# A change to a kernel

A Trainium2 kernel in raw Bass. Each change is traced through the code before it is run; then its result is given, and at the end why.

## The inputs

The reference program's inputs, by name, type and shape:

~~~text
x: float32 [128, 64, 128]
adj: float32 [64, 64]
L0_gnn_W1: float32 [128, 128]
L0_gnn_b1: float32 [128]
L0_gnn_W2: float32 [128, 128]
L0_gnn_b2: float32 [128]
L0_ffn_Wg: float32 [128, 8]
L0_ffn_bg: float32 [8]
L0_ffn_W1: float32 [8, 128, 512]
L0_ffn_b1: float32 [8, 512]
L0_ffn_W2: float32 [8, 512, 128]
L0_ffn_b2: float32 [8, 128]
L1_gnn_Wg0: float32 [128, 128]
L1_gnn_bg0: float32 [128]
L1_gnn_Wg1: float32 [128, 128]
L1_gnn_bg1: float32 [128]
L1_gnn_Wih: float32 [4, 512, 128]
L1_gnn_Whh: float32 [4, 512, 128]
L1_gnn_bih: float32 [4, 512]
L1_gnn_bhh: float32 [4, 512]
L1_ffn_W1: float32 [128, 512]
L1_ffn_b1: float32 [512]
L1_ffn_Wg: float32 [512, 8]
L1_ffn_bg: float32 [8]
L1_ffn_Wd: float32 [8, 512, 128]
L1_ffn_bd: float32 [8, 128]
~~~

## The kernel

This version passes the check below. Parts that the changes do not touch are left out, as marked.

~~~python
from contextlib import ExitStack
import concourse.bass as bass
from concourse import mybir
F32 = mybir.dt.float32
I32 = mybir.dt.int32
BF16 = mybir.dt.bfloat16
ALU = mybir.AluOpType
ACT = mybir.ActivationFunctionType
AX = mybir.AxisListType
ds = bass.ds
P = 128
N = 64
D = 128
B = 128
TILES = B * N // P
GT = 4
GROUPS = TILES // GT
GC = GT * P
# ... lines 19 to 24 left out
FETCHES = GT
# ... lines 26 to 66 left out
def sweep(eng, step, last=GROUPS):
# ... lines 68 to 78 left out
def spectrum(nc, k, sem, A, loads, x_tok):
    with ExitStack() as own:
        def sb(name, shape, dtype=F32):
            return own.enter_context(nc.sbuf_tensor("h_" + name, shape, dtype))
# ... lines 83 to 91 left out
        s2, nrm, rnrm, t, sg, nsg, ic, ntau, xc, yc, ntyc, mc, h2, K = (
            col(n) for n in "s2 nrm rnrm t sg nsg ic ntau xc yc ntyc mc h2 K".split())
# ... lines 94 to 115 left out
        ps, ident, ones, BDU, BDUT, BDAT = k.ps, k.ident, k.ones, k.BDU, k.BDUT, k.BDAT
# ... lines 117 to 128 left out
        def _(sp):
            for h in range(2):
                sp.dma_start(A[:, h * N:(h + 1) * N], loads["adj"]).then_inc(s_adj, 16)
            for q in range(4):
                r = slice(q * TILES // 4, (q + 1) * TILES // 4)
# ... lines 134 to 142 left out
        def _(pool):
            pool.memset(ident[:, :], 0.0).then_inc(s_pool, 1)
            pool.memset(pivot[:, :], 0.0).then_inc(s_pool, 1)
            consts = [pool.memset(ones[:, :], 1.0), pool.memset(BDU[:, :], 0.0), pool.memset(BDUT[:, :], 0.0), pool.memset(BDAT[:, :], 0.0),
# ... lines 147 to 170 left out
        def _(act):
            act.wait_ge(s_turned, 1)
            act.wait_ge(s_const, CONSTS)
            act.activation(BDAT[0:N, 0:N], ps[0][0:N, 0:N], ACT.Copy).then_inc(s_turned_sb, 1)
            act.activation(BDAT[N:P, N:P], ps[0][N:P, 0:N], ACT.Copy).then_inc(s_turned_sb, 1)
            act.wait_ge(s_rowsum, 1)
            act.activation(k.adjsum[:, :].rearrange("p (r t) -> p r t", t=N),
# ... lines 178 to 180 left out
            for i in range(STEPS):
                r = slice(i + 1, N)
# ... lines 183 to 200 left out
            for turn in range(PASSES):
                for c in range(len(LEAVES) - 1):
                    r = slice(LEAVES[c] + (c > 0), LEAVES[c + 1] + 1)
# ... lines 204 to 208 left out
        def _(pe):
# ... lines 210 to 216 left out
            pe.matmul(ps[6][0:1, 0:N], ones[0:N, 0:1], BDAT[0:N, 0:N], start=True, stop=True).then_inc(s_rowsum, 1)
# ... lines 218 to 220 left out
            for i in range(STEPS):
                r = slice(i + 1, N)
# ... lines 223 to 275 left out
        def _(dve):
# ... lines 277 to 303 left out
            for r, o in ((slice(0, N), slice(N, P)), (slice(N, P), slice(0, N))):
# ... lines 305 to 316 left out
            def reflect(i):
                r, rest, at = slice(i + 1, N), slice(i + 2, N), slice(i + 1, i + 2)
# ... lines 319 to 334 left out
                got_h2 = link.put(dot(dve, junk_h[:, r], y[:, r], q[:, r], h2))
                dve.wait_ge(s_scaled, i + 1)
                link.need(got_h2)
                stt(out=x[:, rest], in0=ny[:, rest], scalar=h2, in1=q[:, rest],
                    op0=ALU.mult, op1=ALU.add).then_inc(s_row, 1)
                dve.wait_ge(s_ym, i + 1)
                got_K = link.put(tt_(K, h2, ps[2][:, at], ALU.subtract))
# ... lines 342 to 373 left out
            def counts(turn):
                link(ts_(trial[:, :], k.irow[:, 1:SECT + 1], nwidth, nlo, ALU.mult, ALU.add))
                link(ts_(minors[:, 1, :], trial[:, :], diag2[:, 0:1], None, ALU.add))
                parts = [slice(h * SECT // 2, (h + 1) * SECT // 2) for h in range(2)]
# ... lines 378 to 523 left out
            for r in (slice(0, N), slice(N, P)):
# ... lines 525 to 527 left out
def token_stats(dve, k, g, s_stats):
    for j in range(GT):
        last = dve.bn_stats(k.st6[:, ds(g * GT + j, 1), :].rearrange("p a s -> p (a s)"),
                            k.X[:, ds(g * GT + j, 1), :].rearrange("p a d -> p (a d)"))
# ... lines 532 to 552 left out
def normalize(dve, k, g, u, s_z):
    for j in range(GT):
        last = dve.tensor_scalar(k.ZB[u][:, j * P:(j + 1) * P],
                                 k.X[:, ds(g * GT + j, 1), :].rearrange("p a d -> p (a d)"),
                                 k.mean[:, ds(g * GT + j, 1)], k.rstd[:, ds(g * GT + j, 1)],
                                 ALU.subtract, ALU.mult)
    last.then_inc(s_z, 1)
def group_of(buf, g):
    return buf[:, ds(g * GT, GT), :]
# ... lines 562 to 565 left out
def layer_gnn0(nc, k, sem):
    s_std, s_std_done, s_stats = sem("a_std"), sem("a_std_done"), sem("a_stats")
    z_ready, mixed, mixed_sb = sem("a_z"), sem("a_mixed"), sem("a_mixed_sb")
    up_done, h_ready, dn_done, o_ready, back_done, added = (
        sem("a_up"), sem("a_h"), sem("a_dn"), sem("a_o"), sem("a_back"), sem("a_added"))
    MIX, UP, DN, BACK = [k.ps[0], k.ps[1]], [k.ps[2], k.ps[3]], [k.ps[4], k.ps[5]], [k.ps[6], k.ps[7]]
    with ExitStack() as own:
        O = [own.enter_context(nc.sbuf_tensor(f"a_O{u}", [P, GC], F32)) for u in range(2)]
        HT = [own.enter_context(nc.sbuf_tensor(f"a_H{u}", [P, GC], F32)) for u in range(2)]
        block = own.enter_context(nc.Block())
        @block.vector
        def _(dve):
# ... lines 578 to 580 left out
            normalize(dve, k, 0, 0, z_ready)
            def step(g, u, r):
                first = isinstance(g, int) and g == 0
                v = 1 - u
                if not first:
# ... lines 586 to 588 left out
                    dve.tensor_tensor(O[v][:, :].rearrange("p (t d) -> p t d", d=D),
                                      DN[v][:, :].rearrange("p (t d) -> p t d", d=D),
                                      k.b_g0dn[:, None, :].to_broadcast([P, GT, D]), ALU.add).then_inc(o_ready, 1)
                if not (isinstance(g, int) and g >= GROUPS - 1):
                    if not first:
                        dve.wait_ge(mixed, g)
                    normalize(dve, k, g + 1, v, z_ready)
# ... lines 596 to 603 left out
            dve.wait_ge(added, GROUPS)
            token_stats(dve, k, GROUPS - 1, s_stats)
            dve.wait_ge(s_stats, GROUPS)
        @block.scalar
        def _(act):
            norm_root(act, k, s_std, s_std_done)
            def step(g, u, r):
                if isinstance(g, int) and g == GROUPS:
                    return
                act.wait_ge(mixed, g + 1)
                if not (isinstance(g, int) and g < 2):
                    act.wait_ge(up_done, g - 1)
                act.activation(k.ZS[u][:, :], MIX[u][:, :], ACT.Copy).then_inc(mixed_sb, 1)
# ... lines 617 to 619 left out
                act.activation(HT[u][:, :], UP[u][:, :], ACT.Relu, bias=k.b_g0up[:, :]).then_inc(h_ready, 1)
            sweep(act, step)
        @block.tensor
        def _(pe):
            def step(g, u, r):
                first, end = isinstance(g, int) and g == 0, isinstance(g, int) and g == GROUPS
                v = 1 - u
                if not end:
                    pe.wait_ge(z_ready, g + 1)
                    if not (isinstance(g, int) and g < 2):
                        pe.wait_ge(mixed_sb, g - 1)
                    for j in range(GT):
                        c = slice(j * P, (j + 1) * P)
                        last = pe.matmul(MIX[u][:, c], k.ZB[u][:, c], k.BDU[:, :], start=True, stop=True)
                    last.then_inc(mixed, 1)
                if not first:
                    pe.wait_ge(h_ready, g)
                    if not (isinstance(g, int) and g < 3):
                        pe.wait_ge(o_ready, g - 2)
                    for j in range(GT):
                        c = slice(j * P, (j + 1) * P)
                        last = pe.matmul(DN[v][:, c], HT[v][:, c], k.w_g0[:, 1, :], start=True, stop=True)
                    last.then_inc(dn_done, 1)
                if not end:
                    pe.wait_ge(mixed_sb, g + 1)
                    if not (isinstance(g, int) and g < 2):
                        pe.wait_ge(h_ready, g - 1)
                    pe.matmul(UP[u][:, :], k.w_g0[:, 0, :], k.ZS[u][:, :], start=True, stop=True).then_inc(up_done, 1)
                if not first:
                    pe.wait_ge(o_ready, g)
                    if not (isinstance(g, int) and g < 3):
                        pe.wait_ge(added, g - 2)
                    pe.matmul(BACK[v][:, :], k.BDUT[:, :], O[v][:, :], start=True, stop=True).then_inc(back_done, 1)
# ... lines 653 to 662 left out
def keep_normalized(sp, k, z, z_ready, kept):
    zt = rows_of_tiles(z)
    def step(g, u, r):
        if isinstance(g, int) and g == GROUPS:
            return
        sp.wait_ge(z_ready, g + 1)
        sp.dma_start(group_of(zt, g), k.ZB[u][:, :].rearrange("p (t d) -> p t d", d=D)).then_inc(kept[u], 16)
    sweep(sp, step)
    for u in range(2):
        sp.wait_ge(kept[u], 16 * GROUPS // 2)
def gate0(nc, k, sem, z):
    s_std, s_std_done = sem("b_std"), sem("b_std_done")
    z_ready, turned, turned_sb, logits, logits_sb, s_ex, s_exd = (
# ... lines 676 to 678 left out
    TR, GA = [k.ps[0], k.ps[1]], [k.ps[2], k.ps[3]]
    with ExitStack() as own:
# ... lines 681 to 686 left out
        def _(sp):
            keep_normalized(sp, k, z, z_ready, kept)
        @block.vector
        def _(dve):
# ... lines 691 to 693 left out
            normalize(dve, k, 0, 0, z_ready)
            def step(g, u, r):
                first = isinstance(g, int) and g == 0
                v, before = 1 - u, r - 1 + u
                if not (isinstance(g, int) and g >= GROUPS - 1):
# ... lines 699 to 701 left out
                    normalize(dve, k, g + 1, v, z_ready)
                if not first:
                    dve.wait_ge(logits, g)
                    dve.tensor_tensor(group_of(k.LG, g - 1),
                                      GA[v][:, 0:GT * E].rearrange("p (t e) -> p t e", e=E),
                                      k.b_gate0[:, None, :].to_broadcast([P, GT, E]), ALU.add).then_inc(logits_sb, 1)
            sweep(dve, step)
            dve.wait_ge(logits_sb, GROUPS)
# ... lines 710 to 720 left out
        def _(act):
            norm_root(act, k, s_std, s_std_done)
            def step(g, u, r):
                if isinstance(g, int) and g == GROUPS:
# ... lines 725 to 728 left out
                act.activation(k.ZS[u][:, :], TR[u][:, :], ACT.Copy).then_inc(turned_sb, 1)
# ... lines 730 to 733 left out
        def _(pe):
            def step(g, u, r):
                first, end = isinstance(g, int) and g == 0, isinstance(g, int) and g == GROUPS
                v = 1 - u
                if not end:
                    pe.wait_ge(z_ready, g + 1)
                    if not (isinstance(g, int) and g < 2):
                        pe.wait_ge(turned_sb, g - 1)
                    for j in range(GT):
                        c = slice(j * P, (j + 1) * P)
                        last = pe.transpose(TR[u][:, c], k.ZB[u][:, c], k.ident[:, :])
                    last.then_inc(turned, 1)
                if not first:
# ... lines 747 to 749 left out
                    for j in range(GT):
                        last = pe.matmul(GA[v][:, j * E:(j + 1) * E], k.ZS[v][:, j * P:(j + 1) * P],
# ... lines 752 to 754 left out
def gate1(nc, k, sem, z):
    s_std, s_std_done, z_ready, turned, turned_sb, up, gelu, scores, scores_sb, logits, logits_sb, s_ex, s_exd = (
        sem(f"j_{n}") for n in "std std_done z turned turned_sb up gelu scores scores_sb logits logits_sb ex exd".split())
    kept = [sem(f"j_kept{u}") for u in range(2)]
    TR, UP, SC, GA = k.ps[0:2], k.ps[2:6], k.ps[6], k.ps[7]
    with ExitStack() as own:
        H = [own.enter_context(nc.sbuf_tensor(f"j_H{u}", [P, C, GC], F32)) for u in range(2)]
# ... lines 762 to 766 left out
        def _(sp):
            keep_normalized(sp, k, z, z_ready, kept)
        @block.vector
        def _(dve):
# ... lines 771 to 773 left out
            normalize(dve, k, 0, 0, z_ready)
            def step(g, u, r):
# ... lines 776 to 782 left out
                if not (isinstance(g, int) and g >= GROUPS - 1):
# ... lines 784 to 786 left out
                    normalize(dve, k, g + 1, v, z_ready)
                if not first:
                    dve.wait_ge(logits, g)
                    dve.tensor_tensor(group_of(k.LG, g - 1), GA[:, 0:GT * E].rearrange("p (t e) -> p t e", e=E),
                                      k.b_gate1[:, None, :].to_broadcast([P, GT, E]), ALU.add).then_inc(logits_sb, 1)
            sweep(dve, step)
            dve.wait_ge(logits_sb, GROUPS)
# ... lines 794 to 801 left out
        def _(act):
            norm_root(act, k, s_std, s_std_done)
            def step(g, u, r):
                if isinstance(g, int) and g == GROUPS:
                    return
                act.wait_ge(turned, g + 1)
                if not (isinstance(g, int) and g < 2):
                    act.wait_ge(up, (g - 1) * C)
                act.activation(k.ZS[u][:, :], TR[u][:, :], ACT.Copy).then_inc(turned_sb, 1)
                for c in range(C):
                    act.wait_ge(up, g * C + (c + 1))
                    if c == 0 and not (isinstance(g, int) and g < 2):
                        act.wait_ge(scores, g - 1)
                    act.activation(H[u][:, c, :], UP[c][:, :], ACT.Gelu, bias=k.b_up1[:, c:c + 1]).then_inc(gelu, 1)
# ... lines 816 to 819 left out
        def _(pe):
            def step(g, u, r):
                first, end = isinstance(g, int) and g == 0, isinstance(g, int) and g == GROUPS
                v = 1 - u
                if not end:
                    pe.wait_ge(z_ready, g + 1)
                    if not (isinstance(g, int) and g < 2):
                        pe.wait_ge(turned_sb, g - 1)
                    for j in range(GT):
                        c = slice(j * P, (j + 1) * P)
                        last = pe.transpose(TR[u][:, c], k.ZB[u][:, c], k.ident[:, :])
# ... lines 831 to 838 left out
                if not end:
                    pe.wait_ge(turned_sb, g + 1)
                    for c in range(C):
                        pe.matmul(UP[c][:, :], k.w_up1[:, c * P:(c + 1) * P], k.ZS[u][:, :],
                                  start=True, stop=True).then_inc(up, 1)
                if not first:
# ... lines 845 to 847 left out
                    for j in range(GT):
# ... lines 849 to 852 left out
def route(nc, k, sem, tag, choices, slots):
# ... lines 854 to 860 left out
    with ExitStack() as own:
        def mine(name, shape, dtype=F32):
            return own.enter_context(nc.sbuf_tensor(f"{tag}_{name}", shape, dtype))
# ... lines 864 to 946 left out
def experts(nc, k, sem, tag, z, y, slots, w_up_all, w_up, w_dn, b_up, b_dn):
    w_ready, turned, turned_sb, up, gelu, dn, y_ready, copied = (
        sem(f"{tag}_{n}") for n in "w turned turned_sb up gelu dn y copied".split())
    fetched, stored = ([sem(f"{tag}_{n}{u}") for u in range(2)] for n in ("fetched", "stored"))
    TR, UP, Y = k.ps[0:2], [k.ps[2:4], k.ps[4:6]], k.ps[6:8]
    NT, HALVES = slots // SLOT_TILE, SLOT_TILE // P
    yt = rows_of_tiles(y)
    with ExitStack() as own:
        def mine(name, shape, dtype=F32):
            return [own.enter_context(nc.sbuf_tensor(f"{tag}_{name}{u}", shape, dtype)) for u in range(2)]
        idx = [mine(f"idx{h}_", [P, 1], I32) for h in range(HALVES)]
        Z, ZT, ys = mine("Z", [P, HALVES, P]), mine("ZT", [P, SLOT_TILE]), mine("ys", [P, HALVES, D])
        H = mine("H", [P, C, SLOT_TILE])
# ... lines 960 to 978 left out
        def _(dve):
# ... lines 980 to 986 left out
            def step(t, u, r):
# ... lines 988 to 993 left out
                if not first:
                    v, before = 1 - u, r - 1 + u
                    e = dve.value_load(k.expert[0:1, ds(t - 1, 1)], min_val=0, max_val=E - 1)
                    dve.wait_ge(dn, t)
# ... lines 998 to 1004 left out
        def _(act):
# ... lines 1006 to 1008 left out
            def step(t, u, r):
# ... lines 1010 to 1013 left out
                for c in range(C):
                    if c % 2 == 0:
                        act.wait_ge(up, t * C + (c + 2))
                    if c == 0 and not (isinstance(t, int) and t < 2):
                        act.wait_ge(dn, t - 1)
                    act.activation(H[u][:, c, :], UP[u][c // 2][:, c % 2 * SLOT_TILE:(c % 2 + 1) * SLOT_TILE],
# ... lines 1020 to 1024 left out
        def _(pe):
# ... lines 1026 to 1032 left out
            def step(t, u, r):
# ... lines 1034 to 1037 left out
                if not end:
# ... lines 1039 to 1043 left out
                    for c in range(C):
                        pe.matmul(UP[u][c // 2][:, c % 2 * SLOT_TILE:(c % 2 + 1) * SLOT_TILE],
                                  (w1[u] if w_up is not None else w_up_all)[:, c * P:(c + 1) * P], ZT[u][:, :],
                                  start=True, stop=True).then_inc(up, 1)
                if not (isinstance(t, int) and t >= NT - 1):
                    turn(t + 1, v, r + u)
                if not first:
# ... lines 1051 to 1059 left out
                    last.then_inc(dn, 1)
# ... lines 1061 to 1081 left out
def combine1(nc, k, sem, y, out_tok):
# ... lines 1083 to 1085 left out
    with ExitStack() as own:
        Y = [[own.enter_context(nc.sbuf_tensor(f"v_Y{u}{f}", [P, D], F32)) for f in range(2)] for u in range(FETCHES)]
# ... lines 1088 to 1106 left out
                sp.dma_start(out_tok[:, ds(s * 2, 2), :], k.X[:, ds(s * 2, 2), :]).then_inc(s_out, 16)
            sp.wait_ge(s_out, 16 * STEPS_)
def inverse_root(dve, link, k, v, out, bits, half, t):
    link(dve.tensor_scalar(bits.bitcast(I32), v.bitcast(I32), 1, None, ALU.logical_shift_right))
    link.put(dve.tensor_scalar(half, v, -0.5, None, ALU.mult))
    link(dve.tensor_scalar(out.bitcast(I32), bits.bitcast(I32), -1.0, SEED, ALU.mult, ALU.add))
    for _ in range(3):
        link(dve.tensor_tensor(t, out, half, ALU.mult))
        link(dve.tensor_tensor(t, t, out, ALU.mult))
        link(dve.scalar_tensor_tensor(out=out, in0=t, scalar=1.5, in1=out, op0=ALU.add, op1=ALU.mult))
def gnn1(nc, k, sem, y):
    (scaled, z_ready, mixed, mixed_sb, up, h_ready, dn, o_ready, mix2, h2, used, fed, gated, cell, tanh_c, hid) = (
        sem("d_" + n) for n in
        "scaled z mixed mixed_sb up h dn o mix2 h2 used fed gated cell tanhc hid".split())
    fetched = [sem(f"d_fetched{b}") for b in range(AHEAD)]
    MIX, UP, DN, MIX2, GATE = [k.ps[0], k.ps[7]], k.ps[1], k.ps[2], k.ps[3], k.ps[4:7]
    USED = [0, 2, 3]
    with ExitStack() as own:
        def pair(name):
            return [own.enter_context(nc.sbuf_tensor(f"d_{name}{u}", [P, GC], F32)) for u in range(2)]
        Y = [[own.enter_context(nc.sbuf_tensor(f"d_Y{b}{f}", [P, D], F32)) for f in range(2)] for b in range(AHEAD)]
        O, HT, HS, gi, gg, go, cs, tcs = (pair(n) for n in "O H HS gi gg go cs tc".split())
        gates = {0: gi, 2: gg, 3: go}
        bits, half, root = (own.enter_context(nc.sbuf_tensor(f"d_{n}", [P, GT], F32)) for n in ("bits", "half", "root"))
        block = own.enter_context(nc.Block())
        @block.gpsimd
        def _(pool):
            for n in range(TILES):
                b = n % AHEAD
                if n >= AHEAD:
                    pool.wait_ge(used, n + 1 - AHEAD)
                for f in range(2):
                    pool.indirect_dma_start(Y[b][f][:, :], None, y,
                                            bass.IndirectOffsetOnAxis(ap=k.seat[f][:, n:n + 1], axis=0)
                                            ).then_inc(fetched[b], 16)
        @block.vector
        def _(dve):
            link = Chain(dve, k.ch)
            tt_, ts_, stt = dve.tensor_tensor, dve.tensor_scalar, dve.scalar_tensor_tensor
            def combine(n):
                b = n % AHEAD
                dve.wait_ge(fetched[b], 32 * (n // AHEAD + 1))
                link(stt(out=k.X[:, n, :], in0=Y[b][0][:, :], scalar=k.W1[:, n:n + 1], in1=k.X[:, n, :],
                         op0=ALU.mult, op1=ALU.add))
                stt(out=k.X[:, n, :], in0=Y[b][1][:, :], scalar=k.W2[:, n:n + 1], in1=k.X[:, n, :],
                    op0=ALU.mult, op1=ALU.add).then_inc(used, 1)
            def stats(n):
                dve.wait_ge(used, n + 1)
                link.put(dve.bn_stats(k.st6[:, n, :], k.X[:, n, :]))
            def scale(g):
                r = slice(g * GT, (g + 1) * GT)
                me, ve, mo, vo = (k.st6[:, r, n] for n in (1, 2, 4, 5))
                link.need(link.n)
                got_even = link.put(tt_(k.ga[:, :], me, mo, ALU.subtract))
                got_both = link.put(tt_(k.gb[:, :], ve, vo, ALU.add))
                link.put(tt_(k.gm[:, :], me, mo, ALU.add))
                link.need(got_both)
                got_sum = link.put(ts_(k.gb[:, :], k.gb[:, :], 1.0 / D, EPS, ALU.mult, ALU.add))
                link.need(got_even)
                link(tt_(k.ga[:, :], k.ga[:, :], k.ga[:, :], ALU.mult))
                link.need(got_sum)
                link(stt(out=k.ga[:, :], in0=k.ga[:, :], scalar=0.25, in1=k.gb[:, :], op0=ALU.mult, op1=ALU.add))
                inverse_root(dve, link, k, k.ga[:, :], k.rstd[:, r], bits[:, :], half[:, :], root[:, :])
                stt(out=k.mean[:, r], in0=k.gm[:, :], scalar=-0.5, in1=k.rstd[:, r],
                    op0=ALU.mult, op1=ALU.mult).then_inc(scaled, 1)
            def add_bias(g):
                u = g % 2
                dve.wait_ge(dn, g + 1)
                if g >= 2:
                    dve.wait_ge(mix2, g - 1)
                tt_(O[u][:, :].rearrange("p (t d) -> p t d", d=D), DN[:, :].rearrange("p (t d) -> p t d", d=D),
                    k.b_g1b[:, None, :].to_broadcast([P, GT, D]), ALU.add).then_inc(o_ready, 1)
            def new_cell(g):
                u = g % 2
                dve.wait_ge(gated, g + 1)
                if g >= 2:
                    dve.wait_ge(tanh_c, g - 1)
                tt_(cs[u][:, :], gi[u][:, :], gg[u][:, :], ALU.mult).then_inc(cell, 1)
            def new_state(g):
                u = g % 2
# ... lines 1187 to 1204 stand in the diff
            dve.wait_ge(hid, GROUPS)
        @block.scalar
        def _(act):
            def normalized(g):
                u = g % 2
                act.wait_ge(scaled, g + 1)
                if g >= 2:
                    act.wait_ge(mixed, g - 1)
                for j in range(GT):
                    n = g * GT + j
                    last = act.activation(k.ZB[u][:, j * P:(j + 1) * P], k.X[:, n, :], ACT.Identity,
                                          bias=k.mean[:, n:n + 1], scale=k.rstd[:, n:n + 1])
                last.then_inc(z_ready, 1)
            def gate(g):
                u = g % 2
                act.wait_ge(fed, g + 1)
                if g >= 2:
                    act.wait_ge(hid, g - 1)
                for n, j in enumerate(USED):
# ... lines 1224 to 1256 stand in the diff
                        pe.wait_ge(gated, g - 1)
# ... lines 1258 to 1291 stand in the diff
    return wide, lanes, nw // wide * (B // lanes)
def lstm(nc, k, sem):
    fed, gated, cell, tanh_c, hid = sem("e_fed"), sem("e_gated"), sem("e_cell"), sem("e_tanhc"), sem("e_hid")
    with ExitStack() as own:
        def own_sb(name):
            return [own.enter_context(nc.sbuf_tensor(f"e_{name}{u}", [P, GC], F32)) for u in range(2)]
        gi, gf, gg, go, cs, tcs, hs = (own_sb(n) for n in ("gi", "gf", "gg", "go", "cs", "tc", "hs"))
        tmp = own_sb("tmp")
        gates = [gi, gf, gg, go]
        block = own.enter_context(nc.Block())
        def plan():
            base = 0
            for p in range(2, SKIPS + 1):
                wide, lanes, groups = windows(p)
                yield p, wide, lanes, groups // 2, base
                base += groups * p
        def view(buf, wide, lanes):
            return buf[:, 0:wide * lanes].rearrange("h (w b) -> h w b", b=lanes)
        def state(i, u, s, p, wide, lanes):
            span = k.BIG[:, 0:N // p * p * B].rearrange("h (w s b) -> h w s b", s=p, b=B)
            if lanes == B:
                return span[:, ds((i * 2 + u) * wide, wide), s, :]
            return span[:, ds(i * wide, wide), s, u * lanes:(u + 1) * lanes]
        @block.tensor
        def _(pe):
            for p, wide, lanes, pairs, base in plan():
                with pe.Fori(0, pairs) as i:
                    for s in range(p):
                        for u in range(2):
                            n = i * (2 * p) + (base + 2 * s + u)
                            pe.wait_ge(gated, n + 1)
                            used = [0, 2, 3] if s == 0 else [0, 1, 2, 3]
                            for j in used:
                                w = (p - 1) * GATES + j
                                o = view(k.ps[4 * u + j], wide, lanes)
                                last = pe.matmul(o, k.w_ihT[:, w, :], state(i, u, s, p, wide, lanes),
                                                 start=True, stop=(s == 0))
                            if s:
                                pe.wait_ge(hid, n + 1)
                                for j in used:
                                    w = (p - 1) * GATES + j
                                    last = pe.matmul(view(k.ps[4 * u + j], wide, lanes), k.w_hhT[:, w, :],
                                                     view(hs[u], wide, lanes), start=False, stop=True)
                            last.then_inc(fed, 1)
        @block.scalar
        def _(act):
            act.sem_inc(gated, 2)
            for p, wide, lanes, pairs, base in plan():
                with act.Fori(0, pairs) as i:
                    for s in range(p):
                        for u in range(2):
                            n = i * (2 * p) + (base + 2 * s + u)
                            act.wait_ge(fed, n + 1)
                            act.wait_ge(hid, n + 1)
                            for j in ([0, 2, 3] if s == 0 else [0, 1, 2, 3]):
                                w = (p - 1) * GATES + j
                                last = act.activation(gates[j][u][:, 0:wide * lanes], k.ps[4 * u + j][:, 0:wide * lanes],
                                                      ACT.Tanh if j == 2 else ACT.Sigmoid,
                                                      bias=k.b_lstm[:, w:w + 1])
                            last.then_inc(gated, 1)
                        for u in range(2):
                            n = i * (2 * p) + (base + 2 * s + u)
                            act.wait_ge(cell, n + 1)
                            act.activation(tcs[u][:, 0:wide * lanes], cs[u][:, 0:wide * lanes], ACT.Tanh).then_inc(tanh_c, 1)
        @block.vector
        def _(dve):
            dve.sem_inc(hid, 2)
            link = Chain(dve, k.ch)
            for p, wide, lanes, pairs, base in plan():
                w = wide * lanes
                with dve.Fori(0, pairs) as i:
                    for s in range(p):
                        for u in range(2):
                            n = i * (2 * p) + (base + 2 * s + u)
                            dve.wait_ge(gated, n + 3)
                            if s == 0:
                                dve.tensor_tensor(cs[u][:, 0:w], gi[u][:, 0:w], gg[u][:, 0:w], ALU.mult).then_inc(cell, 1)
                            else:
                                link(dve.tensor_tensor(tmp[u][:, 0:w], gi[u][:, 0:w], gg[u][:, 0:w], ALU.mult))
                                link(dve.tensor_tensor(cs[u][:, 0:w], gf[u][:, 0:w], cs[u][:, 0:w], ALU.mult))
                                dve.tensor_tensor(cs[u][:, 0:w], cs[u][:, 0:w], tmp[u][:, 0:w], ALU.add).then_inc(cell, 1)
                        for u in range(2):
                            n = i * (2 * p) + (base + 2 * s + u)
                            dve.wait_ge(tanh_c, n + 1)
                            if s < p - 1:
                                dve.tensor_tensor(hs[u][:, 0:w], go[u][:, 0:w], tcs[u][:, 0:w], ALU.mult).then_inc(hid, 1)
                            else:
                                dve.tensor_tensor(state(i, u, p - 1, p, wide, lanes), view(go[u], wide, lanes),
                                                  view(tcs[u], wide, lanes), ALU.mult).then_inc(hid, 1)
# ... lines 1381 to 1383 left out
def add_back(nc, k, sem):
    copied, turned, added, s_stats = sem("f_copied"), sem("f_turned"), sem("f_added"), sem("f_stats")
    with nc.Block() as block:
        @block.scalar
        def _(act):
            def step(g, u, r):
                if isinstance(g, int) and g == GROUPS:
# ... lines 1391 to 1393 left out
                act.activation(k.ZS[u][:, :].rearrange("h (b t) -> h b t", t=N),
# ... lines 1395 to 1397 left out
        def _(pe):
            def step(g, u, r):
                if isinstance(g, int) and g == GROUPS:
# ... lines 1401 to 1404 left out
                for j in range(GT):
                    c = slice(j * P, (j + 1) * P)
                    last = pe.transpose(k.ps[u][:, c], k.ZS[u][:, c], k.ident[:, :])
# ... lines 1408 to 1410 left out
        def _(dve):
            def step(g, u, r):
                if isinstance(g, int) and g == GROUPS:
# ... lines 1414 to 1421 left out
            dve.wait_ge(added, GROUPS)
            token_stats(dve, k, GROUPS - 1, s_stats)
            dve.wait_ge(s_stats, GROUPS)
def gnn_ffn_kernel(nc, x, adj, g0_W1, g0_b1, g0_W2, g0_b2, f0_Wg, f0_bg, f0_W1, f0_b1, f0_W2, f0_b2,
# ... lines 1426 to 1428 left out
    with ExitStack() as ctx:
        def sb(name, shape, dtype=F32):
            return ctx.enter_context(nc.sbuf_tensor(name, shape, dtype))
        def sem(name):
            return ctx.enter_context(nc.semaphore(name))
# ... lines 1434 to 1439 left out
        k.w_g1 = sb("w_g1", [P, 2, D])
# ... lines 1441 to 1457 left out
        k.b_g1a = sb("b_g1a", [1, D])
# ... lines 1459 to 1464 left out
        k.BDAT = sb("BDAT", [P, P])
        k.adjsum = sb("adjsum", [1, GC])
        k.ga, k.gb, k.gm, k.gs = (sb(n, [P, GT]) for n in ("ga", "gb", "gm", "gs"))
# ... lines 1468 to 1479 left out
        k.ZB = [sb(f"ZB{u}", [P, GC]) for u in range(2)]
        k.ZS = [sb(f"ZS{u}", [P, GC]) for u in range(2)]
# ... lines 1482 to 1486 left out
        rest = [(k.w_g0[:, 0, :], g0_W1), (k.w_g0[:, 1, :], g0_W2), (k.b_g0dn[:, :], everywhere(g0_b2)),
                (k.w_gate0[:, :], f0_Wg), (k.b_gate0[:, :], everywhere(f0_bg)),
                (k.w_up0[:, :, :], up0),
                (k.w_g1[:, 0, :], g1_W0), (k.w_g1[:, 1, :], g1_W1),
                (k.b_g1a[:, :], g1_b0.rearrange("(o d) -> o d", o=1)), (k.b_g1b[:, :], everywhere(g1_b1)),
# ... lines 1492 to 1550 left out
~~~

## The check

Each version is built for the chip and then run in the instruction-level simulator with its race detector on. The run must end, and the outputs must be finite and agree with the reference within bounds. A version can fail by a data race, a semaphore race, a deadlock, NaN or inf, wrong values, a read of memory that it has not written, or a refusal by the build. The simulator fills memory that was never written with NaN and refuses most reads of bytes that still belong to an earlier tile.

## Change 1, to the kernel above

~~~diff
--- before.py
+++ after.py
@@ -1187,18 +1187,17 @@
                 dve.wait_ge(tanh_c, g + 1)
                 tt_(sequences(k.BIG, g).rearrange("h t b -> h b t"), go[u][:, :].rearrange("h (b t) -> h b t", t=N),
                     tcs[u][:, :].rearrange("h (b t) -> h b t", t=N), ALU.mult).then_inc(hid, 1)
-            for g in range(GROUPS + 2):
+            for g in range(GROUPS + 3):
                 for j in range(GT):
                     if g < GROUPS:
                         combine(g * GT + j)
                         stats(g * GT + j)
-                    if j == 1 and g >= 2:
-                        new_cell(g - 2)
-                    if j == 2:
-                        if g >= 2:
-                            new_state(g - 2)
-                        if 1 <= g <= GROUPS:
-                            add_bias(g - 1)
+                    if j == 0 and g >= 3:
+                        new_state(g - 3)
+                if 1 <= g <= GROUPS:
+                    add_bias(g - 1)
+                if 2 <= g <= GROUPS + 1:
+                    new_cell(g - 2)
                 if g < GROUPS:
                     scale(g)
             link.reset()
@@ -1224,33 +1223,56 @@
                     last = act.activation(gates[j][u][:, :], GATE[n][:, :], ACT.Tanh if j == 2 else ACT.Sigmoid,
                                           bias=k.b_lstm[:, j:j + 1])
                 last.then_inc(gated, 1)
-            for g in range(GROUPS + 2):
+            normalized(0)
+            for g in range(GROUPS + 1):
                 u = g % 2
-                if g < GROUPS:
-                    normalized(g)
-                if 1 <= g <= GROUPS:
-                    gate(g - 1)
                 if g < GROUPS:
                     act.wait_ge(mixed, g + 1)
                     if g >= 2:
                         act.wait_ge(up, g - 1)
                     act.activation(k.ZS[u][:, :], MIX[u][:, :], ACT.Copy).then_inc(mixed_sb, 1)
-                if 1 <= g <= GROUPS:
-                    act.wait_ge(cell, g)
-                    act.activation(tcs[1 - u][:, :], cs[1 - u][:, :], ACT.Tanh).then_inc(tanh_c, 1)
+                if g >= 1:
+                    act.wait_ge(mix2, g)
+                    if g >= 3:
+                        act.wait_ge(fed, g - 2)
+                    act.activation(HS[1 - u][:, :], MIX2[:, :], ACT.Relu).then_inc(h2, 1)
                 if g < GROUPS:
                     act.wait_ge(up, g + 1)
                     if g >= 2:
                         act.wait_ge(dn, g - 1)
                     act.activation(HT[u][:, :], UP[:, :], ACT.Relu).then_inc(h_ready, 1)
-                    act.wait_ge(mix2, g + 1)
-                    if g >= 2:
-                        act.wait_ge(fed, g - 1)
-                    act.activation(HS[u][:, :], MIX2[:, :], ACT.Relu).then_inc(h2, 1)
+                if g >= 1:
+                    gate(g - 1)
+                    act.wait_ge(cell, g)
+                    act.activation(tcs[1 - u][:, :], cs[1 - u][:, :], ACT.Tanh).then_inc(tanh_c, 1)
+                if g < GROUPS - 1:
+                    normalized(g + 1)
         @block.tensor
         def _(pe):
             for g in range(GROUPS + 1):
                 u = g % 2
+                if g < GROUPS:
+                    pe.wait_ge(z_ready, g + 1)
+                    if g >= 2:
+                        pe.wait_ge(mixed_sb, g - 1)
+                    for j in range(GT):
+                        c = slice(j * P, (j + 1) * P)
+                        last = pe.matmul(MIX[u][:, c], k.ZB[u][:, c], k.BDAT[:, :], start=True, stop=True)
+                    last.then_inc(mixed, 1)
+                if g >= 1:
+                    pe.wait_ge(o_ready, g)
+                    if g >= 2:
+                        pe.wait_ge(h2, g - 1)
+                    for j in range(GT):
+                        c = slice(j * P, (j + 1) * P)
+                        last = pe.matmul(MIX2[:, c], O[1 - u][:, c], k.BDAT[:, :], start=True, stop=True)
+                    last.then_inc(mix2, 1)
+                if g < GROUPS:
+                    pe.wait_ge(mixed_sb, g + 1)
+                    if g >= 1:
+                        pe.wait_ge(h_ready, g)
+                    pe.matmul(UP[:, :], k.w_g1[:, 0, :], k.ZS[u][:, :], start=True, stop=False)
+                    pe.matmul(UP[:, :], k.b_g1a[:, :], k.adjsum[:, :], start=False, stop=True).then_inc(up, 1)
                 if g >= 1:
                     pe.wait_ge(h2, g)
                     if g >= 2:
@@ -1258,34 +1280,14 @@
                     for n, j in enumerate(USED):
                         last = pe.matmul(GATE[n][:, :], k.w_ihT[:, j, :], HS[1 - u][:, :], start=True, stop=True)
                     last.then_inc(fed, 1)
-                if g == GROUPS:
-                    break
-                pe.wait_ge(z_ready, g + 1)
-                if g >= 2:
-                    pe.wait_ge(mixed_sb, g - 1)
-                for j in range(GT):
-                    c = slice(j * P, (j + 1) * P)
-                    last = pe.matmul(MIX[u][:, c], k.ZB[u][:, c], k.BDAT[:, :], start=True, stop=True)
-                last.then_inc(mixed, 1)
-                pe.wait_ge(mixed_sb, g + 1)
-                if g >= 1:
-                    pe.wait_ge(h_ready, g)
-                pe.matmul(UP[:, :], k.w_g1[:, 0, :], k.ZS[u][:, :], start=True, stop=False)
-                pe.matmul(UP[:, :], k.b_g1a[:, :], k.adjsum[:, :], start=False, stop=True).then_inc(up, 1)
-                pe.wait_ge(h_ready, g + 1)
-                if g >= 1:
-                    pe.wait_ge(o_ready, g)
-                for j in range(GT):
-                    c = slice(j * P, (j + 1) * P)
-                    last = pe.matmul(DN[:, c], HT[u][:, c], k.w_g1[:, 1, :], start=True, stop=True)
-                last.then_inc(dn, 1)
-                pe.wait_ge(o_ready, g + 1)
-                if g >= 1:
-                    pe.wait_ge(h2, g)
-                for j in range(GT):
-                    c = slice(j * P, (j + 1) * P)
-                    last = pe.matmul(MIX2[:, c], O[u][:, c], k.BDAT[:, :], start=True, stop=True)
-                last.then_inc(mix2, 1)
+                if g < GROUPS:
+                    pe.wait_ge(h_ready, g + 1)
+                    if g >= 1:
+                        pe.wait_ge(o_ready, g)
+                    for j in range(GT):
+                        c = slice(j * P, (j + 1) * P)
+                        last = pe.matmul(DN[:, c], HT[u][:, c], k.w_g1[:, 1, :], start=True, stop=True)
+                    last.then_inc(dn, 1)
 def windows(n_skip):
     nw = N // n_skip
     wide, lanes = {2: (4, B), 3: (7, B // 2), 4: (4, B)}[n_skip]
~~~

### Trace

1. The diff, hunk by hunk.
- DVE loop of `gnn1`: trips go from GROUPS+2 to GROUPS+3. `new_state` moves from g-2 to g-3 and is placed after j=0. `add_bias(g-1)` and `new_cell(g-2)` move behind the tile loop, before `scale(g)`. Buffers: O, cs, BIG, DN (ps[2]); semaphores `o_ready`, `cell`, `hid`.
- ACT loop: `normalized(0)` is hoisted and `normalized(g+1)` ends the trip. The order inside is now ZS(g), HS(g-1), HT(g), gate(g-1), tanh(g-1). The HS copy shifts by one group.
- PE loop: the order is now MIX(g), MIX2(g-1), UP(g), GATE(g-1), DN(g). MIX2 shifts by one group and reads `O[1 - u]`. The `break` is replaced by guards.
- No allocation, shape or bank is changed, so no space sum is needed.

2. Sizes. B=128, N=64 and P=128 give TILES=64, GT=4, GROUPS=16. Banks: MIX ps[0] and ps[7], UP ps[1], DN ps[2], MIX2 ps[3], GATE ps[4..6]. A [128,512] fp32 output fills exactly one 2 KiB bank, so each bank needs its reader finished before the next writer.

3. Trip counts. DVE g runs 0..18.
- `add_bias(g-1)` runs for g=1..16, giving groups 0..15.
- `new_cell(g-2)` runs for g=2..17, giving 0..15.
- `new_state(g-3)` runs for g=3..18, giving 0..15.
- ACT and PE run g=0..16. ZS, HT, MIX, UP and DN are guarded by `g < GROUPS`; HS, gate, tanh, MIX2 and GATE run for g=1..16.
- `normalized(0)` plus `g < GROUPS - 1` gives 0..15.

Every semaphore reaches 16, and the closing `dve.wait_ge(hid, GROUPS)` is met.

4. Can the first trips hang?
- DVE g=0: combine, then `scale(0)` gives scaled=1.
- ACT: `normalized(0)` gives z_ready=1.
- PE g=0: MIX(0) gives mixed=1. ACT's ZS(0) gives mixed_sb=1, PE's UP(0) gives up=1, ACT's HT(0) gives h_ready=1, and PE's DN(0) gives dn=1.
- ACT then waits scaled>=2 in `normalized(1)`. DVE g=1 runs `add_bias(0)` on dn>=1, giving o_ready=1, then `scale(1)`. That releases it.
- PE g=1: MIX(1), MIX2(0) on o_ready>=1, and UP(1) once ACT's ZS(1) is in. ACT does HS(0) on mix2>=1, HT(1) on up>=2, then `gate(0)` on fed>=1. GATE(0) needs h2>=1, which HS(0) gave.
- ACT's tanh(0) waits cell>=1. That comes from `new_cell(0)` at DVE g=2, behind `add_bias(1)` on dn>=2. DN(1) needs h_ready>=2 and o_ready>=1, both already set. `new_cell(0)` needs gated>=1, set before the tanh. Released.

5. A middle trip, g=5.
- ACT's tanh(4) waits cell>=5, from DVE g=6. Before it, DVE g=6 does `new_state(3)` on tanh_c>=4 (ACT g=4), `add_bias(5)` on dn>=6 and mix2>=4, and `new_cell(4)` on gated>=5 and tanh_c>=3.
- DN(5) sits behind GATE(4) on PE, which needs h2>=5 and gated>=4. HS(4) and HT(5) precede `gate(4)` on ACT.
- `gate(4)` waits hid>=3, from `new_state(2)` at DVE g=5, j=0, which needs tanh_c>=3 from ACT g=3.
- `normalized(6)` then needs scaled>=7, from the end of DVE g=6, after `new_cell(4)`.

Each arrow points at something earlier, so no cycle exists. The later state position costs nothing here, because `gate` only needs the state two groups back.

6. The tail.
- ACT g=16: HS(15) on mix2>=16, `gate(15)` on fed>=16 and hid>=14 (`new_state(13)`, DVE g=16), then tanh(15) on cell>=16 from DVE g=17.
- DVE g=16 runs `add_bias(15)` on dn>=16 (PE g=15) and `new_cell(14)` on gated>=15. DVE g=17 runs `new_state(14)` on tanh_c>=15, then `new_cell(15)`. g=18 runs `new_state(15)` on tanh_c>=16. The gathers on the Pool queue depend only on `used`, which combine advances. The hang suspicion closes.

7. PSUM reuse, with each overwrite against its reader.
- MIX[u](g): `pe.wait_ge(mixed_sb, g - 1)` covers ZS(g-2).
- MIX2(g-1): `pe.wait_ge(h2, g - 1)` covers the read of MIX2(g-2) by HS(g-2).
- UP(g): `pe.wait_ge(h_ready, g)` covers HT(g-1).
- GATE(g-1): gated>=g-1 covers `gate(g-2)`, whose last activation carries the increment. The Trainium skill's PSUM page says the ScalarE queue is strict FIFO.
- DN(g): `pe.wait_ge(o_ready, g)` covers `add_bias(g-1)`.

The readers wait mixed, mix2, up, fed and dn at the right index. Those increments ride on the last matmul, and the TensorE page states that matmuls complete in program order. The UP pair `start=True, stop=False` then `start=False, stop=True` stays adjacent, with nothing else in ps[1]. No bank conflict follows.

8. SBUF reuse. Is any double buffer overwritten too soon now that indices moved?
- ZB[u] by `normalized(g)`: mixed>=g-1 covers MIX(g-2).
- ZS[u]: up>=g-1 covers UP(g-2).
- HS[1-u] for g-1: `act.wait_ge(fed, g - 2)` covers GATE(g-3), same parity. For g=1,2 the buffers are fresh.
- HT[u]: dn>=g-1 covers DN(g-2).
- O[u] by `add_bias(g)`: mix2>=g-1 covers MIX2(g-2). The read `O[1 - u]` at PE trip g is group g-1, matching the writer's parity.
- cs[u] by `new_cell(g)`: tanh_c>=g-1 covers tanh(g-2).
- go by `gate(g)`: hid>=g-1 covers `new_state(g-2)`. gi and gg were read by `new_cell(g-2)`, whose cell>=g-1 ACT already waited for before tanh(g-2).
- tcs written by tanh(g-1): the preceding `gate(g-1)` waited hid>=g-2, which covers `new_state(g-3)`.

All close on a printed wait.

9. Removed waits. The old `act.wait_ge(mix2, g+1)` and PE's `o_ready, g + 1` went with their shifted uses. Their replacements `mix2, g` and `o_ready, g` name group g-1, which is what is read. HS data is read by GATE under h2>=g, also group g-1.

10. DVE neighbours. `add_bias`, `new_cell` and `new_state` touch none of ga, gb, gm, st6 or X. `scale` still begins with `link.need(link.n)`, and the stats still wait `used`. The same-engine read-after-write hazard that the VectorE page warns of does not arise at the new positions: what these read comes from ACT or PE under semaphores, apart from the constant `k.b_g1b`, which no DVE instruction here writes. The bodies of `Chain` and `sequences` are left out; neither call changes form. Each semaphore still has a single incrementing engine with ordered increments, and waits are `>=`, so no semaphore race appears.

11. Weighing. The riskiest new access is the late `new_state(g-3)` reading go and tcs while ACT runs ahead; `act.wait_ge(hid, g - 1)` in `gate` closes it. No fault was found, so the forecast is that the version passes.

Verdict before the run: it passes the check (chance of passing: 94 in 100).

### Result

The version passed the check. It also gave the right result on a Trainium2 chip.

## Why change 1 passed

A near version deadlocked:

~~~text
DeadlockException: Deadlock detected!
simulate(): machine quiescent with 17 timeline(s) still parked — deadlock:
  core 0 I-7445: parked on SemWait { wait: SyncWait { sync_type: semaphore, id: 153, ant_name: Some("d_used"), wait_mode: sem_ge_imm, wait_value: Some(11), wait_reg: None }, receive_overhead_ns: 8 }
  core 0 I-7904: parked on SemWait { wait: SyncWait { sync_type: semaphore, id: 157, ant_name: Some("d_tanhc"), wait_mode: sem_ge_imm, wait_value: Some(1), wait_reg: None }, receive_overhead_ns: 7 }
[cut]
~~~

From that version to this one:

~~~diff
--- before.py
+++ after.py
@@ -1188,15 +1188,15 @@
                 tt_(sequences(k.BIG, g).rearrange("h t b -> h b t"), go[u][:, :].rearrange("h (b t) -> h b t", t=N),
                     tcs[u][:, :].rearrange("h (b t) -> h b t", t=N), ALU.mult).then_inc(hid, 1)
-            for g in range(GROUPS + 2):
+            for g in range(GROUPS + 3):
                 for j in range(GT):
                     if g < GROUPS:
                         combine(g * GT + j)
                         stats(g * GT + j)
-                    if j == 0 and g >= 2:
-                        new_cell(g - 2)
-                    if j == 1 and g >= 2:
-                        new_state(g - 2)
-                    if j == 2 and 1 <= g <= GROUPS:
-                        add_bias(g - 1)
+                    if j == 0 and g >= 3:
+                        new_state(g - 3)
+                if 1 <= g <= GROUPS:
+                    add_bias(g - 1)
+                if 2 <= g <= GROUPS + 1:
+                    new_cell(g - 2)
                 if g < GROUPS:
                     scale(g)
@@ -1244,9 +1244,8 @@
                 if g >= 1:
                     gate(g - 1)
+                    act.wait_ge(cell, g)
+                    act.activation(tcs[1 - u][:, :], cs[1 - u][:, :], ACT.Tanh).then_inc(tanh_c, 1)
                 if g < GROUPS - 1:
                     normalized(g + 1)
-                if g >= 1:
-                    act.wait_ge(cell, g)
-                    act.activation(tcs[1 - u][:, :], cs[1 - u][:, :], ACT.Tanh).then_inc(tanh_c, 1)
         @block.tensor
         def _(pe):
~~~

The rule comes from the code: DVE must not wait for a tanh that ACT issues only after a `normalized` whose `scaled` count DVE gives later in that trip.

In the near version, ACT at g=1 ran `gate(0)`, then `normalized(2)`, which waits scaled>=3, and only then the tanh of group 0. DVE at g=2 ran `new_cell(0)` at j=0 and `new_state(0)` at j=1, which waits tanh_c>=1; `scale(2)`, which makes scaled 3, came after it. I-7904 waits `d_tanhc` for 1, so it is likely `new_state(0)`. By then combines 0 to 9 had run, so used stood at 10, and I-7445, waiting `d_used` for 11, is likely the Pool gather behind it. The message is cut, so ACT's parked wait is not printed.

Here ACT issues the tanh before `if g < GROUPS - 1:` and `normalized(g + 1)`, needing only `act.wait_ge(cell, g)`. DVE takes `new_state(g - 3)` a trip later, so `scale(2)` waits for no tanh of group 0. By trace either move alone breaks this cycle; neither alone was run. `new_cell(0)` needs gated>=1 and stands behind `add_bias(1)`, which waits dn>=2; DN(1) depends on HT(1), which ACT issues before its tanh.

The trace in hindsight. Steps 4 and 5 decided it: they follow `act.wait_ge(cell, g)` back through `new_cell`, `add_bias` and DN, and place `normalized(g + 1)` behind the tanh, the very ordering the near version lacked. Step 10 is false in "Each semaphore still has a single incrementing engine": `fetched[b]` is raised by two gathers of 16 each, and the Trainium skill's DMA page says all 16 SDMA engines post on the Pool path. No hunk touches it, and the wait is for the full 32 per round. Step 3's "Every semaphore reaches 16" holds as a final count only for the semaphores raised once a group: `used` is raised once a tile and ends at 64. Step 10 also passes over the left-out bodies of `Chain` and `sequences`. The passing run and the chip result settle the hang question for this order of work.

To carry over. When work is reordered on two in-order queues, list for each wait which instruction on the other queue stands ahead of the awaited increment, and check that this one does not need something the waiter issues later.
